# A change to a kernel

A Trainium2 kernel in raw Bass. Each change is traced through the code before it is run; then its result is given, and at the end why.

## The inputs

The reference program's inputs, by name, type and shape:

~~~text
x: float32 [8, 128, 512]
ctx_1024: float32 [8, 2048, 512]
L0_xattn_wq: float32 [512, 512]
L0_xattn_bq: float32 [512]
L0_xattn_wk: float32 [512, 512]
L0_xattn_bk: float32 [512]
L0_xattn_wv: float32 [512, 512]
L0_xattn_bv: float32 [512]
L0_xattn_wo: float32 [512, 512]
L0_xattn_bo: float32 [512]
L0_attn_Wq: float32 [1024, 512]
L0_attn_Wk: float32 [1024, 512]
L0_attn_Wv: float32 [1024, 512]
L0_attn_Wo: float32 [512, 1024]
L0_attn_lq1: float32 [16, 32]
L0_attn_lk1: float32 [16, 32]
L0_attn_lq2: float32 [16, 32]
L0_attn_lk2: float32 [16, 32]
L0_attn_rms_scale: float32 [64]
L0_ffn_gate_w: float32 [512, 8]
L0_ffn_gate_b: float32 [8]
L0_ffn_expert_w: float32 [8, 512, 512]
L0_ffn_expert_b: float32 [8, 512]
~~~

## The kernel

This version passes the check below. Parts that the changes do not touch are left out, as marked.

~~~python
from contextlib import ExitStack
import numpy as np
import concourse.bass as bass
from concourse import mybir
F32 = mybir.dt.float32
F32R = mybir.dt.float32r
BF16 = mybir.dt.bfloat16
ALU = mybir.AluOpType
ACT = mybir.ActivationFunctionType
AX = mybir.AxisListType
RMAX = bass.bass_isa.ReduceOp.max
P = 128
B = 8
D = 512
# ... lines 15 to 17 left out
HD = 32
G = D // P
# ... lines 20 to 30 left out
def product(nc, out, lhs, rhs, first, last):
    nc.tensor.matmul(out, lhs[0], rhs[0], start=first, stop=False)
    nc.tensor.matmul(out, lhs[0], rhs[1], start=False, stop=False)
    return nc.tensor.matmul(out, lhs[1], rhs[0], start=False, stop=last)
def f32(ap):
    return ap.bitcast(F32)
def reached(engine, sem, count):
    if not isinstance(count, int) or count > 0:
        engine.wait_ge(sem, count)
def make_identity(nc, pool, ident, step):
    nc.gpsimd.memset(ident[:, :], 0.0).then_inc(step, 1)
    pool.wait_ge(step, 1)
    nc.gpsimd.affine_select(out=ident[:, :], in_=ident[:, :], compare_op=ALU.not_equal, fill=1.0,
                            base=0, pattern=[[-1, P]], channel_multiplier=1).then_inc(step, 1)
class Shared:
    def __init__(self, nc, ctx):
        def sem(name):
            return ctx.enter_context(nc.semaphore(name))
        self.ident = ctx.enter_context(nc.sbuf_tensor("ident", [P, P], F32))
        self.o_st = ctx.enter_context(nc.sbuf_tensor("b_o", [P, 2, P], F32))
        base = nc.sbuf_base
        ctx.enter_context(nc.sbuf_tensor("arena", [P, 2 * KD * KV], F32))
        side = nc.sbuf_base
        ctx.enter_context(nc.sbuf_tensor("side", [P, KD * KV], F32))
# ... lines 55 to 59 left out
        self.cT = [at(i * QUARTER, f"cT{i}", 2, KD, 512, dt=F32R) for i in range(2)]
# ... lines 61 to 74 left out
        self.woT = [at((2 + i) * KD * D, f"woT{i}", KD, D, dt=F32R, origin=side) for i in range(2)]
        self.v2 = at(0, "v2", B, W2, origin=side)
        self.experts = at(0, "experts_sb", 2, KD, D, origin=side)
        self.q_out = [sem(f"q_out{i}") for i in range(4)]
        self.hi_done = sem("b_hi_done")
        self.split_done = sem("b_split_done")
        self.k_done = sem("b_k_done")
# ... lines 82 to 87 stand in the diff
        self.wo_hi = sem("wo_hi")
        self.wo_lo = sem("wo_lo")
        self.o_in = [sem(f"o_in{i}") for i in range(2)]
        self.wqk_in = [sem(f"wqk_in{i}") for i in range(2)]
        self.Wo_in = sem("Wo_in_s")
        self.expert_in = [sem(f"expert_in{i}") for i in range(2)]
class Norm:
    def __init__(self, nc, ctx, name, parts=((0, B),)):
# ... lines 96 to 103 left out
        self.step = ctx.enter_context(nc.semaphore(f"{name}_step"))
# ... lines 105 to 141 left out
        act.wait_ge(self.step, self.first_step(part + 1) - 5)
        self.nc.scalar.activation(self.root[:, t0:t1], self.veps[:, t0:t1], ACT.Sqrt).then_inc(self.root_ready, 1)
    def apply(self, x, out, t):
        return self.nc.vector.tensor_scalar(out, x, self.mv[:, t, 0:1], self.rstd[:, t:t + 1],
                                            ALU.subtract, ALU.mult)
def key_place(b, g, c):
    return (g * 4 + c if b % 2 == 0 else c * 4 + g) * 512
# ... lines 149 to 154 stand in the diff
    with ExitStack() as ctx:
        def sb(name, shape, dt=F32):
            return ctx.enter_context(nc.sbuf_tensor(name, shape, dt))
        def sem(name):
            return ctx.enter_context(nc.semaphore(name))
        ident, w_sb, wkT, wvT, cT, v = shared.ident, shared.w_sb, shared.wkT, shared.wvT, shared.cT, shared.v
        cin_in = shared.cin_in
# ... lines 162 to 166 left out
        bank = [ctx.enter_context(nc.psum_tensor(f"a_ps{i}", [P, 512], F32)) for i in range(8)]
# ... lines 168 to 172 left out
        full = sem("a_full")
# ... lines 174 to 188 left out
        place = {u: i for i, u in enumerate(order)}
        parts = kT[:, :].rearrange("p (g c d) -> p g c d", g=G, c=4)
        xs = [parts[:, t // 2, 1 + t % 2, :] for t in range(B)]
        RING = len(bank)
# ... lines 193 to 197 left out
        def _(sp):
            def load_context(p, h):
                sp.dma_start(cin[:, h, :, :], ctx_in[0, (2 * p + h) * 2 * P:(2 * p + h + 1) * 2 * P, :]
                             .rearrange("(o p) d -> p o d", p=P)).then_inc(cin_in[h], 16)
            def load_weights(i):
                sp.dma_start(w_sb[i], weights[i][0].rearrange("(o p) d -> p o d", p=P)).then_inc(w_in[i], 16)
            load_weights(0)
            for h in range(2):
                load_context(0, h)
            load_weights(1)
            with nc.allow_non_contiguous_dma(reason="512 numbers"):
                sp.dma_start(bk[:, :], w["bk"].rearrange("(g p) -> p g", p=P)).then_inc(b_in, 16)
                sp.dma_start(bq[:, :], w["bq"].rearrange("(g p) -> p g", p=P)).then_inc(b_in, 16)
# ... lines 211 to 220 stand in the diff
                             q_st[:, n % 4, :].rearrange("p (b t) -> p b t", b=4)).then_inc(q_out[n % 4], 16)
        @block.gpsimd
        def _(pool):
            make_identity(nc, pool, ident, const)
        @block.tensor
        def _(pe):
            def wait_evicted(kind, i, j):
# ... lines 228 to 230 left out
                elif kind == "c":
                    pe.wait_ge(shared.split_done, count)
                elif kind == "x":
                    pe.wait_ge(x_lo, count)
                elif kind == "k":
                    pe.wait_ge(shared.k_done, count)
                elif kind == "v":
# ... lines 238 to 241 left out
            for u, (kind, i, j) in enumerate(order):
                if u >= RING:
                    wait_evicted(*order[u - RING])
                out = bank[u % RING]
                if kind == "w":
                    if j == 0:
                        pe.wait_ge(w_in[i], 16)
                    for o in range(KD):
                        last = nc.tensor.transpose(out[:, o * P:(o + 1) * P], w_sb[i][:, o, j * P:(j + 1) * P],
                                                   ident[:, :])
                elif kind == "c":
                    h, kk = divmod(j, 2)
                    if kk == 0:
                        pe.wait_ge(cin_in[h], 16 * (i + 1))
                    for k in range(2):
                        for o in range(2):
                            last = nc.tensor.transpose(out[:, (2 * k + o) * P:(2 * k + o + 1) * P],
                                                       cin[:, h, o, (2 * kk + k) * P:(2 * kk + k + 1) * P], ident[:, :])
                elif kind == "x":
                    if j == 0:
                        pe.wait_ge(normed, 4 * i + 4)
                    for t in range(4):
                        last = nc.tensor.transpose(out[:, t * P:(t + 1) * P], xs[4 * i + t][:, j * P:(j + 1) * P],
                                                   ident[:, :])
                elif kind == "k":
                    if j == 0:
                        pe.wait_ge(w_lo, counted("w", 0, KD - 1))
                        pe.wait_ge(shared.split_done, counted("c", 0, 3))
                    for k in range(KD):
                        last = product(nc, out[:, :], [a[:, k, j * P:(j + 1) * P] for a in wkT],
                                       [a[:, 0, k, :] for a in cT], k == 0, k == KD - 1)
                elif kind == "v":
                    if j == 0:
                        pe.wait_ge(w_lo, counted("w", 1, KD - 1))
                    for k in range(KD):
                        last = product(nc, out[:, :], [a[:, 0, k, j * P:(j + 1) * P] for a in cT],
# ... lines 278 to 285 left out
                last.then_inc(full, 1)
        @block.scalar
        def _(act):
            for u, (kind, i, j) in enumerate(order):
# ... lines 290 to 293 left out
                act.wait_ge(full, u + 1)
                out = bank[u % RING]
                if kind == "w":
                    nc.scalar.activation(weights[i][1][0][:, j, :], out[:, :], ACT.Copy).then_inc(w_hi, 1)
                elif kind == "c":
                    nc.scalar.activation(context_place(cT[0], i, j), two(out), ACT.Copy).then_inc(shared.hi_done, 1)
                elif kind == "x":
                    nc.scalar.activation(xT[0][:, j, i * 512:(i + 1) * 512], out[:, :], ACT.Copy).then_inc(x_hi, 1)
                elif kind == "k":
# ... lines 303 to 305 left out
                elif kind == "v":
                    nc.scalar.activation(v[:, j * D:(j + 1) * D], out[:, :], ACT.Copy).then_inc(shared.v_done, 1)
# ... lines 308 to 314 left out
        def _(dve):
# ... lines 316 to 322 left out
            for u, (kind, i, j) in enumerate(order):
                if (kind, i, j) == ("w", 1, 2):
                    statistics(0)
                elif (kind, i, j) == ("c", 1, 0):
                    statistics(1)
                elif (kind, i, j) == ("c", 1, 2):
                    norm.vector(dve)
                    norm.done(dve)
                elif (kind, i, j) == ("w", 2, 0):
                    applied(0)
                elif (kind, i, j) == ("w", 2, 2):
                    applied(1)
                count = counted(kind, i, j)
                out = bank[u % RING]
                if kind == "w":
                    hi, lo = [a[:, j, :] for a in weights[i][1]]
                    dve.wait_ge(w_hi, count)
                    nc.vector.tensor_tensor(lo, out[:, :], f32(hi), ALU.subtract).then_inc(w_lo, 1)
                elif kind == "c":
                    hi, lo = [context_place(a, i, j) for a in cT]
                    dve.wait_ge(shared.hi_done, count)
                    nc.vector.tensor_tensor(lo, two(out), f32(hi), ALU.subtract).then_inc(shared.split_done, 1)
                elif kind == "x":
                    hi, lo = [a[:, j, i * 512:(i + 1) * 512] for a in xT]
                    dve.wait_ge(x_hi, count)
                    nc.vector.tensor_tensor(lo, out[:, :], f32(hi), ALU.subtract).then_inc(x_lo, 1)
def cross_attention(nc, x, ctx_in, w, q_d, o_d, cin, kT, shared):
    with ExitStack() as ctx:
        def sb(name, shape, dt=F32):
            return ctx.enter_context(nc.sbuf_tensor(name, shape, dt))
        def sem(name):
            return ctx.enter_context(nc.semaphore(name))
        SLOTS = B * G
        SLOT = 8
        CHUNK = 4
        BUFS = 7
        FIRST, LAST = SLOT, (SLOTS + 4) * SLOT + 3
        ADDS = 2 * CHUNK - 1
        MAXIMA = CHUNK * CHUNK
        TAIL = SLOTS - 4
        def steps(beat, first, every, count):
            n, r = divmod(beat - first, every)
# ... lines 365 to 371 stand in the diff
            return steps(beat, 20, 2, SLOTS * CHUNK)
        def move_step(beat):
            return score_step(beat - 1)
        def turned_slot(beat):
            return steps(beat, 27, SLOT, SLOTS)
        def spread_slot(beat):
            return steps(beat, 28, SLOT, SLOTS)
        def exp_step(beat):
            return steps(beat, 30, 2, SLOTS * CHUNK)
        def value_steps(beat):
            n = steps(beat, 34, 4, SLOTS * CHUNK // 2)
            return () if n is None else (2 * n, 2 * n + 1)
        def sum_slot(beat):
            return steps(beat, 40, SLOT, SLOTS)
        def normal_slot(beat):
            return steps(beat, 40, SLOT, SLOTS)
        BANKS = 3
        RING, BANK, LAST_IN = {}, {}, {}
        def enter(unit, beat):
            banks = BANKS if beat < SLOTS * SLOT else BANKS - 1
            RING[unit] = len(RING)
            BANK[unit] = RING[unit] % banks
            LAST_IN[unit] = after[BANK[unit]]
# ... lines 395 to 402 stand in the diff
            if (s0 := turned_slot(beat)) is not None:
                enter(("M", s0, 0), beat)
            if (s0 := spread_slot(beat)) is not None:
                enter(("B", s0, 0), beat)
        def value_places(b, t):
# ... lines 408 to 414 stand in the diff
        bv = sb("b_bv", [P, G])
        q = sb("b_q", [P, 3, P])
        s = sb("b_s", [P, BUFS, CHUNK, HG * P])
        mx = sb("b_mx", [P, HG, P])
        top = sb("b_top", [P, 2, HG])
        spread = sb("b_spread", [P, HG, P])
        mb = sb("b_mb", [P, HG * P])
        acc = sb("b_acc", [P, 2, HG * P])
        rD = sb("b_rD", [P, P])
        oq = sb("b_oq", [P, P])
        o_st = shared.o_st
        work = [ctx.enter_context(nc.psum_tensor(f"b_work{i}", [P, 512], F32)) for i in range(BANKS)]
# ... lines 427 to 432 stand in the diff
        hi_done, split_done, k_done, v_done = shared.hi_done, shared.split_done, shared.k_done, shared.v_done
        mx_done = sem("b_mx_done")
        s_moved = sem("b_s_moved")
        top_done = sem("b_top_done")
        spread_done = sem("b_spread_done")
        mb_done = sem("b_mb_done")
        s_full = sem("b_s_full")
# ... lines 440 to 450 left out
        def _(sp):
            with nc.allow_non_contiguous_dma(reason="512 numbers"):
                sp.dma_start(bk[:, :], w["bk"].rearrange("(g p) -> p g", p=P)).then_inc(bias_in, 16)
                sp.dma_start(bv[:, :], w["bv"].rearrange("(g p) -> p g", p=P)).then_inc(bias_in, 16)
            for i in range(4):
                sp.wait_ge(shared.q_out[i], 32)
            def load_queries(n):
                b, g = divmod(n, G)
# ... lines 459 to 472 stand in the diff
                    load_queries(n // CHUNK + 3)
                n = normal_slot(beat - 1)
                if n is not None and n < SLOTS - 1:
                    b, g = divmod(n, G)
                    sp.wait_ge(o_done, n + 1)
                    sp.dma_start(o_d[g, b, :, :], o_st[:, n % 2, :]).then_inc(o_out[n % 2], 16)
                if beat == SLOTS * SLOT + 2:
                    sp.wait_ge(work_full, RING["V", SLOTS - 1, CHUNK - 1] + 1)
                    sp.dma_start(shared.wo, w["wo"].rearrange("(o p) d -> p o d", p=P)).then_inc(shared.wo_in, 16)
                    sp.dma_start(shared.x1, x.rearrange("b p d -> p b d")).then_inc(shared.x_in, 16)
                if n == SLOTS - 3:
# ... lines 484 to 488 left out
                if n == SLOTS - 2:
                    for i in range(2):
                        sp.wait_ge(o_out[i], 16 * (SLOTS // 2 - i))
                    for g in range(G - 1):
                        sp.dma_start(shared.o_sb[:, g, B - 1, :], o_d[g, B - 1]).then_inc(shared.o_in[1], 16)
            sp.wait_ge(o_done, SLOTS)
            sp.dma_start(o_d[G - 1, B - 1, :, :], o_st[:, (SLOTS - 1) % 2, :]).then_inc(o_out[(SLOTS - 1) % 2], 16)
        @block.gpsimd
        def _(pool):
            nc.gpsimd.memset(ones[:, :], 1.0).then_inc(const, 1)
            for n in range(TAIL * CHUNK):
                m, c = divmod(n, CHUNK)
# ... lines 501 to 510 left out
                        nc.gpsimd.tensor_tensor(acc[:, :, :], acc[:, :, :], s[:, buf, 2 * i:2 * i + 2, :],
                                                ALU.add).then_inc(sum_done, 1)
        def sums_of(n):
            m, c = divmod(n, CHUNK)
            return m * ADDS + 2 * c + 1
        @block.tensor
        def _(pe):
            pe.wait_ge(const, 1)
# ... lines 519 to 527 stand in the diff
                    elif kind == "M":
                        pe.wait_ge(top_done, m + 1)
                    else:
                        pe.wait_ge(mb_done, m + 1)
# ... lines 532 to 547 stand in the diff
                    pe.wait_ge(split_done, (p + 1) * CHUNK)
                for k in range(KD):
                    last = product(nc, bank[:, :], [a[:, k, g * P:(g + 1) * P] for a in wkT],
                                   [a[:, p % 2, k, :] for a in cT], k == 0, k == KD - 1)
                last.then_inc(work_full, 1)
            def values(p, i):
                bank = bank_of(("V", p, i))
                for k in range(KD):
                    last = product(nc, bank[:, :], [a[:, p % 2, k, i * P:(i + 1) * P] for a in cT],
                                   [a[:, k, :] for a in wvT], k == 0, k == KD - 1)
                last.then_inc(work_full, 1)
            def keys_of(n):
                m, c = divmod(n, CHUNK)
                b, g = divmod(m, G)
                return m, c, key_place(b, g, c)
            def column_scores(n):
# ... lines 564 to 567 left out
                reached(pe, s_moved, n)
# ... lines 569 to 574 left out
            def outputs(n):
                m, c = divmod(n, CHUNK)
                b, g = divmod(m, G)
# ... lines 578 to 591 left out
            def chunk_denominators(n):
# ... lines 593 to 595 left out
                for i in range(CHUNK):
                    for j in range(HG):
                        last = nc.tensor.matmul(work[BANKS - 1][j * HD:(j + 1) * HD, 0:P], ones[:, :],
# ... lines 599 to 605 left out
                        last = nc.tensor.matmul(psO[j * HD:(j + 1) * HD, P:2 * P], ones[:, :],
                                                acc[:, i, j * P:(j + 1) * P], start=i == 0, stop=i == 1)
                last.then_inc(od_full, 1)
            def turn(kind, m, src, ready, count):
                bank = bank_of((kind, m, 0))
                pe.wait_ge(ready, count)
                for j in range(HG):
# ... lines 613 to 620 stand in the diff
                    denominators(m)
                if (n := score_step(beat)) is not None:
                    column_scores(n)
                if (x0 := projected(beat)) is not None:
                    p, u = x0
                    if u < CHUNK:
                        keys(p, u)
                    else:
                        values(p, u - CHUNK)
                if (m := turned_slot(beat)) is not None:
                    turn("M", m, mx, mx_done, (m + 1) * MAXIMA)
                if (m := spread_slot(beat)) is not None:
                    turn("B", m, spread, spread_done, m + 1)
                    if m == SLOTS - 1:
                        pe.wait_ge(shared.wo_in, 16)
                        pe.wait_ge(s_moved, SLOTS * CHUNK)
                        for k in range(KD):
                            for o in range(KD):
                                last = nc.tensor.transpose(psS[:, k, o * P:(o + 1) * P],
                                                           shared.wo[:, o, k * P:(k + 1) * P], ident[:, :])
                            last.then_inc(shared.wo_full, 1)
        @block.scalar
        def _(act):
            act.wait_ge(bias_in, 32)
            for beat in range(FIRST, LAST):
                if beat > FIRST and (x0 := projected(beat - 1)) is not None:
                    p, u = x0
                    b, c = divmod(p, CHUNK)
                    if u < CHUNK:
                        i, bank = RING["K", p, u], work[BANK["K", p, u]]
                        act.wait_ge(work_full, i + 1)
# ... lines 652 to 656 left out
                    else:
                        u -= CHUNK
                        i, bank = RING["V", p, u], work[BANK["V", p, u]]
                        act.wait_ge(work_full, i + 1)
# ... lines 661 to 664 left out
                        if step == P:
                            nc.scalar.activation(v[:, at[0]:at[0] + D], bank[:, :],
                                                 ACT.Copy).then_inc(v_done, 1)
                        else:
                            rows = v.rearrange("p (g r) -> p g r", r=step)
                            if step == D:
                                first = at[0] // D
                                out = rows[:, first:first + G, at[0] % D:at[0] % D + P]
                            else:
                                out = rows[:, :, at[0]:at[0] + P]
                            nc.scalar.activation(out, bank[:, :].rearrange("p (g r) -> p g r", g=G),
                                                 ACT.Copy).then_inc(v_done, 1)
                if (m := spread_slot(beat - 1)) is not None:
                    i, bank = RING["B", m, 0], work[BANK["B", m, 0]]
                    act.wait_ge(work_full, i + 1)
                    reached(act, sub_done, m * CHUNK)
                    nc.scalar.activation(mb[:, :], bank[:, :], ACT.Copy).then_inc(mb_done, 1)
                    if m == SLOTS - 1:
                        for k in range(KD):
# ... lines 684 to 693 stand in the diff
                                         .broadcast_to([P, HG, P]), ACT.Copy).then_inc(spread_done, 1)
                if (n := exp_step(beat)) is not None:
                    act.wait_ge(sub_done, n + 1)
                    part = s[:, n % BUFS, :, :].rearrange("p t n -> p (t n)")
                    nc.scalar.activation(part, part, ACT.Exp, scale=SCALE).then_inc(exp_done, 1)
                if (m := normal_slot(beat)) is not None:
                    g = m % G
# ... lines 701 to 705 left out
                if (n := move_step(beat)) is not None:
                    act.wait_ge(mx_done, CHUNK * (n + 1))
                    if n >= BUFS:
                        act.wait_ge(pv_done, n - BUFS + 1)
                        if (n - BUFS) // CHUNK < TAIL:
                            act.wait_ge(sum_done, sums_of(n - BUFS))
                    nc.scalar.activation(s[:, n % BUFS, :, :].rearrange("p t (j q) -> p t j q", j=HG),
                                         psS[:, :, :].rearrange("p j (t q) -> p t j q", t=CHUNK),
# ... lines 714 to 720 stand in the diff
                    dve.wait_ge(work_full, i + 1)
                    reached(dve, spread_done, m - 1)
                    nc.vector.tensor_reduce(top[:, m % 2, :], bank[:, :].rearrange("p (j k) -> p j k", j=HG),
                                            AX.X, ALU.max).then_inc(top_done, 1)
                if (n := exp_step(beat)) is not None:
                    m, c = divmod(n, CHUNK)
                    dve.wait_ge(s_moved, n + 1)
                    if c == 0:
                        dve.wait_ge(mb_done, m + 1)
                    nc.vector.tensor_tensor(
                        s[:, n % BUFS, :, :], s[:, n % BUFS, :, :],
                        mb[:, :].rearrange("p (o n) -> p o n", o=1).broadcast_to([P, CHUNK, HG * P]),
                        ALU.subtract).then_inc(sub_done, 1)
                if (m := normal_slot(beat)) is not None:
                    if m == SLOTS - 1:
                        for k in range(KD):
                            dve.wait_ge(shared.wo_hi, k + 1)
                            nc.vector.tensor_tensor(shared.woT[1][:, k, :], psS[:, k, :], f32(shared.woT[0][:, k, :]),
                                                    ALU.subtract).then_inc(shared.wo_lo, 1)
                    if m < TAIL:
                        dve.wait_ge(od_full, m + 1)
                    else:
                        dve.wait_ge(pv_done, (m + 1) * CHUNK)
                    sums = psO[:, P:2 * P] if m < TAIL else work[BANKS - 1][:, 0:P]
                    nc.vector.reciprocal(rD[:, :], sums).then_inc(rd_done, 1)
                    dve.wait_ge(rd_done, m + 1)
# ... lines 747 to 756 stand in the diff
                        part = psS[:, :, t * P:(t + 1) * P]
                        if n % CHUNK == 0 and t == 0:
                            nc.vector.tensor_copy(mx[:, :, :], part).then_inc(mx_done, 1)
                        else:
                            dve.wait_ge(mx_done, n * CHUNK + t)
                            nc.vector.tensor_tensor(mx[:, :, :], part, mx[:, :, :], ALU.max).then_inc(mx_done, 1)
def transpose_units(nc, pe, bank, ident, src, blocks, u, full, lo_done):
    for k in range(src.shape[2] // P):
        for o4 in range(blocks // 4):
            if u >= len(bank):
                pe.wait_ge(lo_done, u - len(bank) + 1)
            for o in range(4):
                last = nc.tensor.transpose(bank[u % len(bank)][:, o * P:(o + 1) * P],
                                           src[:, 4 * o4 + o, k * P:(k + 1) * P], ident)
            last.then_inc(full, 1)
            u += 1
    return u
class SelfConstants:
    def __init__(self, nc, ctx):
        def sb(name, shape, dt=F32):
            return ctx.enter_context(nc.sbuf_tensor(name, shape, dt))
# ... lines 778 to 784 left out
def output_projection(nc, w, w_next, o_d, wn, consts, shared):
    with ExitStack() as ctx:
        def sb(name, shape, dt=F32):
            return ctx.enter_context(nc.sbuf_tensor(name, shape, dt))
        def sem(name):
            return ctx.enter_context(nc.semaphore(name))
        ident, o_sb, woT, x1, x1T = shared.ident, shared.o_sb, shared.woT, shared.x1, shared.x1T
# ... lines 792 to 808 left out
        bank = [ctx.enter_context(nc.psum_tensor(f"c_ps{i}", [P, 512], F32)) for i in range(4)]
# ... lines 810 to 812 left out
        full = sem("c_full")
        hi_done = sem("c_hi")
# ... lines 815 to 850 left out
        def _(pe):
            u = 0
            pe.wait_ge(shared.wo_lo, KD)
            for t in range(B):
# ... lines 855 to 857 left out
                reached(pe, lo_done, u - 3)
# ... lines 859 to 861 left out
                last.then_inc(full, 1)
# ... lines 863 to 865 left out
            for half in range(2):
                pe.wait_ge(normed, 4 * half + 4)
                u = transpose_units(nc, pe, bank, ident[:, :], xn[:, 4 * half:4 * half + 4, :], 4, u, full, lo_done)
# ... lines 869 to 873 left out
        def _(act):
            for n, (u, (hi, _)) in enumerate(places()):
                if u == U_X:
                    for part, b0, b1, i in batches:
                        act.wait_ge(shared.o_in[i], 16 * G)
                        for g in range(G):
                            nc.scalar.activation(oT[0][:, g, part], o_sb[:, g, b0:b1, :].rearrange("p b t -> p (b t)"),
                                                 ACT.Copy).then_inc(o_hi, 1)
# ... lines 882 to 884 left out
                act.wait_ge(full, u + 1)
                nc.scalar.activation(hi, bank[u % 4][:, :], ACT.Copy).then_inc(hi_done, 1)
# ... lines 887 to 889 left out
        def _(dve):
            at = list(places())
            def lo(n):
                u, (hi, low) = at[n]
                dve.wait_ge(hi_done, n + 1)
                nc.vector.tensor_tensor(low, bank[u % 4][:, :], f32(hi), ALU.subtract).then_inc(lo_done, 1)
            for i, (part, b0, b1, _) in enumerate(batches):
                for g in range(G):
                    dve.wait_ge(o_hi, i * G + g + 1)
                    nc.vector.tensor_tensor(oT[1][:, g, part], o_sb[:, g, b0:b1, :].rearrange("p b t -> p (b t)"),
                                            f32(oT[0][:, g, part]), ALU.subtract).then_inc(o_lo, 1)
# ... lines 901 to 906 left out
            for t in range(B):
                dve.wait_ge(bo_ready, t + 1)
                dve.wait_ge(full, t + 1)
# ... lines 910 to 913 left out
                if t == 1:
                    dve.wait_ge(lam_exp, 1)
                    nc.vector.tensor_tensor(lam_d[:, :], lam_e[:, 1:2], lam_e[:, 0:1], ALU.subtract).then_inc(lam_step, 1)
                    dve.wait_ge(lam_step, 4)
                    nc.vector.tensor_scalar(lam_diag[:, :], ident[0:HEADS, 0:HEADS], lam_d[:, 0:1], None,
# ... lines 919 to 937 left out
            nc.vector.tensor_copy(consts.ident_b[:, :], ident[:, :])
            nc.vector.tensor_copy(consts.mask_b[:, :, :], mask[:, :].rearrange("p (o n) -> p o n", o=1)
                                  .broadcast_to([P, HG, P]))
class SelfBuffers:
    def __init__(self, nc, ctx, wn_at, shared):
        base = nc.sbuf_base
        ctx.enter_context(nc.sbuf_tensor("wT", [P, 4 * KD * W2], F32))
# ... lines 945 to 961 left out
def self_projections(nc, w, q2_d, k2_d, v2, wn, bufs, consts, shared):
    with ExitStack() as ctx:
        def sb(name, shape, dt=F32):
            return ctx.enter_context(nc.sbuf_tensor(name, shape, dt))
        def sem(name):
            return ctx.enter_context(nc.semaphore(name))
        ident, x1T = shared.ident, shared.x1T
        wT, woT = bufs.wT, bufs.woT
        st = sb("d_st", [P, 4, 512])
        bank = [ctx.enter_context(nc.psum_tensor(f"d_ps{i}", [P, 512], F32)) for i in range(8)]
        w_in = shared.wqk_in
        full = sem("d_full")
        hi_done = sem("d_hi")
# ... lines 975 to 983 left out
        def _(sp):
# ... lines 985 to 988 left out
            sp.wait_ge(full, U_KT)
# ... lines 990 to 999 left out
            sp.wait_ge(full, U_V)
# ... lines 1001 to 1003 left out
        def _(pe):
            def weight(i, u):
                pe.wait_ge(w_in[i % 2], 16 * (i // 2 + 1))
                return transpose_units(nc, pe, bank, ident[:, :], wn[:, i % 2, :, :], KB, u, full, done)
            def heads(r, u, first):
                pe.wait_ge(done, first)
                for blk in range(KB):
                    for half in range(2):
# ... lines 1012 to 1015 left out
                        last.then_inc(full, 1)
# ... lines 1017 to 1024 left out
            u = transpose_units(nc, pe, bank, ident[:, :], shared.Wo, KD, u, full, done)
            pe.wait_ge(done, U_K)
            for t in range(1):
                for half in range(2):
# ... lines 1029 to 1032 left out
                    last.then_inc(full, 1)
                    u += 1
        def places():
            u = n = 0
            for kind, r in (("w", 0), ("w", 1), ("h", 0), ("w", 0), ("h", 1), ("o", 1)):
                for i in range(PU if kind == "h" else TU):
                    if kind == "o":
                        yield u, None, [a[:, i, :] for a in woT]
                    elif kind == "w":
# ... lines 1042 to 1047 left out
        def _(act):
            for u, n, place in places():
                if n is None:
                    act.wait_ge(full, u + 1)
                    nc.scalar.activation(place[0], bank[u % 8][:, :], ACT.Copy).then_inc(hi_done, 1)
        @block.vector
        def _(dve):
            split = 0
            for u, n, place in places():
                if n is None:
                    split += 1
                    dve.wait_ge(hi_done, split)
                    nc.vector.tensor_tensor(place[1], bank[u % 8][:, :], f32(place[0]), ALU.subtract).then_inc(done, 1)
                else:
                    dve.wait_ge(full, u + 1)
                    if n >= 4:
                        dve.wait_ge(st_out[n % 4], 16 * (n // 4))
                    if n < PU:
                        nc.vector.tensor_scalar(place, bank[u % 8][:, :], -SCALE, None, ALU.mult).then_inc(done, 1)
                    else:
                        nc.vector.tensor_copy(place, bank[u % 8][:, :]).then_inc(done, 1)
            for i in range(2):
                u = U_V + i
                dve.wait_ge(full, u + 1)
                nc.vector.tensor_copy(v2[:, i // 2, (i % 2) * 512:(i % 2 + 1) * 512],
                                      bank[u % 8][:, :]).then_inc(done, 1)
def differential_attention_and_experts(nc, w_next, out_d, q2_d, k2_d, v2, bufs, consts, shared, norm):
    with ExitStack() as ctx:
        def sb(name, shape, dt=F32):
            return ctx.enter_context(nc.sbuf_tensor(name, shape, dt))
        def sem(name):
            return ctx.enter_context(nc.semaphore(name))
        N = KB // 2
        ident, x1 = shared.ident, shared.x1
# ... lines 1082 to 1207 left out
        def _(pool):
            def normed(b, hf, i, turned):
                pool.wait_ge(norm_step, b * 12 + (6 * hf - 12))
                if turned:
# ... lines 1212 to 1217 left out
            def root_of_mean(b, hf):
# ... lines 1219 to 1230 left out
                nc.gpsimd.tensor_tensor(nt[:, heads], three[:, heads], nt[:, heads], ALU.subtract).then_inc(norm_step, 1)
# ... lines 1232 to 1249 left out
            for e in range(1, NE):
                r = e % 2
                pool.wait_ge(expert_hi, e + 1)
                nc.gpsimd.tensor_tensor(ws[1][:, r, :, :], shared.experts[:, r, :, :], f32(ws[0][:, r, :, :]),
                                        ALU.subtract).then_inc(expert_lo[r], 1)
        @block.tensor
        def _(pe):
            def masks(b, hf, maps):
                for j in maps:
                    reached(pe, exp_done, b * 8 + (4 * hf + j - 3))
                    nc.tensor.matmul(psS[:, j, :, :], ident_b[:, :], mask_b[:, :, :], start=True, stop=False)
            def scores(b, hf):
                pe.wait_ge(qk_in[hf], b * 32 + 32)
                for u in range(N):
                    for j in range(HG):
                        rows = slice(j * HD, (j + 1) * HD)
                        last = nc.tensor.matmul(psS[:, j, u, :], q2[rows, hf, u, :], k2[rows, hf, u, :],
                                                start=False, stop=u == N - 1)
                last.then_inc(s_full, 1)
            def turn_maps(b, hf, i):
                pe.wait_ge(a_done, b * 4 + (2 * hf + i - 1))
                reached(pe, aT_done, b * 4 + (2 * hf + i - 2))
                for u in range(N):
                    last = nc.tensor.transpose(psA[:, u, :], sm[:, 1 - hf, i, 0, u, :], ident[:, :])
                last.then_inc(a_full, 1)
            def outputs(b, hf, turned):
                p = 1 - hf
                reached(pe, o_copied, b * 2 + (hf - 2))
                if turned:
                    pe.wait_ge(w_lo, b * 2 + (hf - 4))
                for h in range(2):
                    reached(pe, v_done[h], b + (hf - 1))
# ... lines 1282 to 1289 left out
            def turn_outputs(b, hf, back):
# ... lines 1291 to 1293 left out
                for j in range(4):
                    last = nc.tensor.transpose(psO[hf][:, j * P:(j + 1) * P],
                                               on[:, (4 * hf + j) * P:(4 * hf + j + 1) * P], ident[:, :])
                last.then_inc(w_full, 1)
            def project(b, ks):
                if ks[0] % 4 == 0:
                    pe.wait_ge(w_lo, b * 2 + (ks[0] // 4 - 5))
                if ks[0] == 0:
                    reached(pe, v_done[1], min(b, B - 1))
                    reached(pe, x_done, b - 3)
# ... lines 1304 to 1308 left out
            def values(b, h, end):
                if h == 1:
                    pe.wait_ge(v_done[0], b + 1)
                elif end:
                    pe.wait_ge(x_done, b - 2)
                else:
                    reached(pe, v_done[1], b)
# ... lines 1316 to 1319 left out
            def turn_inputs(h, banks):
                pe.wait_ge(normed_in, 4 * h + 4)
                for k in range(KD):
                    for t in range(4):
                        last = nc.tensor.transpose(banks[k][:, t * P:(t + 1) * P],
                                                   xn[:, 4 * h + t, k * P:(k + 1) * P], ident[:, :])
# ... lines 1326 to 1333 left out
            def experts():
                pe.wait_ge(expert_lo[0], 1)
                for n, (kind, e, t) in enumerate(units):
# ... lines 1337 to 1343 left out
                    if (kind, e, t) == ("e", 0, 5):
                        pe.wait_ge(zT_done, 2)
                        for i in range(B):
                            last = nc.tensor.transpose(psW[:, i * NE:(i + 1) * NE], zT[0:NE, i * P:(i + 1) * P],
                                                       ident[0:NE, 0:NE])
                        last.then_inc(z_full, 1)
                    if (kind, e, t) == ("e", 2, 0):
                        pe.wait_ge(z_step, Z_STEPS)
                        for h in range(2):
                            last = nc.tensor.transpose(psW[:, h * P:(h + 1) * P],
                                                       gate[:, 4 * h:4 * h + 4, :].rearrange("p t e -> p (t e)"), ident[:, :])
                        last.then_inc(gateT_full, 1)
                    bank = ring[n % len(ring)]
                    if kind == "e":
                        reached(pe, unit_done, before_unit(n))
# ... lines 1359 to 1364 left out
                    else:
# ... lines 1366 to 1369 left out
                        rows = slice(t * 32, (t + 1) * 32)
                        nc.tensor.matmul(bank, gateT[rows, e, :], bias[rows, :], start=True,
# ... lines 1372 to 1406 left out
        def _(act):
            def batch(b, front, back, out, end):
                if not front and not back and out:
                    norm.scalar(act, 0)
                for hf in range(2):
                    def turned_maps(ago, i):
                        step = 2 * (hf - ago) + i
                        act.wait_ge(a_full, b * 4 + (step + 1))
                        reached(act, pv_done, b * 4 + (step - 1))
                        nc.scalar.activation(aT[:, i, :, :], psA[:, :, :], ACT.Copy).then_inc(aT_done, 1)
                    def exponentials(i):
                        for j in (2 * i, 2 * i + 1):
                            act.wait_ge(low_done, b * 6 + (3 * hf + min(j, 2) + 1))
                            if j % 2 == 0:
                                reached(act, a_full, b * 4 + (2 * hf + i - 3))
# ... lines 1422 to 1430 left out
                    if values_left(b, front) and hf == 1:
                        act.wait_ge(v_full, b * 2 + 1)
                        nc.scalar.activation(v2[:, b + 1, half(0)], psW[:, :], ACT.Copy).then_inc(v_done[0], 1)
                    if front:
                        exponentials(1)
                    if out:
                        act.wait_ge(w_full, b * 2 + (hf - 3))
                        reached(act, y_full, b * 2 + (hf - 5))
                        nc.scalar.activation(oT[0][:, 4 * hf:4 * hf + 4, :].rearrange("p k t -> p (k t)"), psO[hf][:, :],
                                             ACT.Copy, scale=rs[:, 0:1]).then_inc(w_hi, 1)
                    if b == B + 1 and hf == 0:
                        act.wait_ge(v_full, 2 * (B - 1))
                        act.wait_ge(gate_in, 32)
                        nc.scalar.activation(gws[0][:, :, :], gw[:, :, :], ACT.Copy).then_inc(gw_hi, 1)
# ... lines 1445 to 1449 left out
                    if back if hf == 0 else front:
                        act.wait_ge(pv_done, b * 4 + 2 * hf)
                        reached(act, on_done, b * 2 + (hf - 2))
                        nc.scalar.activation(o_sb[:, half(1 - hf)], psO[1 - hf][:, :], ACT.Copy).then_inc(o_copied, 1)
                    if front:
                        turned_maps(0, 0)
            def inputs_hi(h, banks):
                for k in range(KD):
                    act.wait_ge(x_full, 4 * h + k + 1)
                    nc.scalar.activation(xT[0][:, k, half(h)], banks[k], ACT.Copy).then_inc(x_hi, 1)
            def gate_out(h, bank):
                act.wait_ge(zT_full, h + 1)
                nc.scalar.activation(zT[0:NE, half(h)], bank[0:NE, :], ACT.Copy).then_inc(zT_done, 1)
            def split_expert(e):
# ... lines 1464 to 1467 left out
                nc.scalar.activation(ws[0][:, r, :, :].rearrange("p k d -> p (k d)"),
                                     shared.experts[:, r, :, :].rearrange("p k d -> p (k d)"),
                                     ACT.Copy).then_inc(expert_hi, 1)
# ... lines 1471 to 1477 left out
            for e in range(2, NE):
                split_expert(e)
                if e == 3:
                    act.wait_ge(gateT_full, 1)
                    nc.scalar.activation(gateT[:, :, :].rearrange("p h t -> p (h t)"), psW[:, 0:2 * P],
                                         ACT.Copy).then_inc(gateT_done, 1)
        @block.vector
        def _(dve):
# ... lines 1486 to 1501 left out
            def batch(b, front, back, out, end):
                if not front and not back and out:
                    norm.vector(dve, 0)
                for hf in range(2):
                    if end if hf == 0 else out:
                        p = 1 - hf
                        dve.wait_ge(w_hi, b * 2 + (hf - 4))
                        nc.vector.scalar_tensor_tensor(
                            out=oT[1][:, 4 * p:4 * p + 4, :].rearrange("p k t -> p (k t)"), in0=psO[p][:, :],
                            scalar=rs[:, 0:1], in1=f32(oT[0][:, 4 * p:4 * p + 4, :]).rearrange("p k t -> p (k t)"),
                            op0=ALU.mult, op1=ALU.subtract).then_inc(w_lo, 1)
# ... lines 1513 to 1519 left out
                    if back if hf == 0 else front:
                        weigh(b, hf - 1, 1 - hf, 1)
                        reached(dve, norm_step, b * 12 + (6 * hf - 17))
# ... lines 1523 to 1537 left out
                    if b == B + 1 and hf == 0:
# ... lines 1539 to 1542 left out
                        nc.vector.tensor_tensor(gws[1][:, :, :], gw[:, :, :], f32(gws[0][:, :, :]),
                                                ALU.subtract).then_inc(gw_lo, 1)
                    if b == B + 1 and hf == 1:
                        inputs_lo(0, flat)
                        dve.wait_ge(expert_hi, 1)
                        nc.vector.tensor_tensor(ws[1][:, 0, :, :], shared.experts[:, 0, :, :], f32(ws[0][:, 0, :, :]),
                                                ALU.subtract).then_inc(expert_lo[0], 1)
# ... lines 1550 to 1552 left out
            def inputs_lo(h, banks):
                for k in range(KD):
                    dve.wait_ge(x_hi, 4 * h + k + 1)
                    nc.vector.tensor_tensor(xT[1][:, k, half(h)], banks[k], f32(xT[0][:, k, half(h)]),
                                            ALU.subtract).then_inc(x_lo, 1)
# ... lines 1558 to 1576 left out
            nc.vector.tensor_tensor(z[:, :, :], z[:, :, :], over_experts(r1), ALU.subtract).then_inc(z_step, 1)
# ... lines 1578 to 1610 left out
def perceiver_layer(nc, x, ctx_in, wx, wa, wf, out):
# ... lines 1612 to 1615 left out
    with ExitStack() as ctx:
        shared = Shared(nc, ctx)
        with ExitStack() as inner:
            cin = inner.enter_context(nc.sbuf_tensor("cin", [P, 2, 2, D], F32))
            kT = inner.enter_context(nc.sbuf_tensor("b_kT", [P, G * KV], F32))
            queries_and_first_chunk(nc, x, ctx_in, wx, q_d, cin, kT, shared)
            cross_attention(nc, x, ctx_in, wx, q_d, o_d, cin, kT, shared)
# ... lines 1623 to 1651 left out
~~~

## The check

Each version is built for the chip and then run in the instruction-level simulator with its race detector on. The run must end, and the outputs must be finite and agree with the reference within bounds. A version can fail by a data race, a semaphore race, a deadlock, NaN or inf, wrong values, a read of memory that it has not written, or a refusal by the build. The simulator fills memory that was never written with NaN and refuses most reads of bytes that still belong to an earlier tile.

## Change 1, to the kernel above

~~~diff
--- before.py
+++ after.py
@@ -82,6 +82,7 @@
         self.v_done = sem("b_v_done")
         self.o_out = [sem(f"o_out{i}") for i in range(2)]
         self.cin_in = [sem(f"cin_in{i}") for i in range(2)]
+        self.raw_in = [sem(f"raw_in{i}") for i in range(2)]
         self.x_in = sem("x_in")
         self.wo_in = sem("wo_in")
         self.wo_full = sem("wo_full")
@@ -149,6 +150,12 @@
 def context_place(a, p, n):
     h, kk = divmod(n, 2)
     return a[:, p % 2, 2 * kk:2 * kk + 2, h * 2 * P:(h + 1) * 2 * P]
+def load_blocks(sp, ctx_in, cin, raw_in, p, k):
+    rows = ctx_in[p // 4, (p % 4) * 512:(p % 4 + 1) * 512, k * P:(k + 1) * P]
+    blocks = rows.rearrange("(t j) (i c) -> i j t c", j=32, i=4)
+    for i in range(4):
+        sp.dma_start(cin[32 * i:32 * i + 32, 0, k % 2, :].rearrange("j (t c) -> j t c", c=32),
+                     blocks[i]).then_inc(raw_in[k % 2], 16)
 def two(ps):
     return ps[:, :].rearrange("p (k t) -> p k t", k=2)
 def queries_and_first_chunk(nc, x, ctx_in, w, q_d, cin, kT, shared):
@@ -211,10 +218,12 @@
             for g in range(G):
                 sp.dma_start(parts[:, g, 1:3, :], x[2 * g:2 * g + 2].rearrange("b p d -> p b d")).then_inc(x_in[g // 2], 16)
             load_weights(2)
-            for p in range(2):
-                for h in range(2):
-                    sp.wait_ge(full, place["c", p, 2 * h + 1] + 1)
-                    load_context(p + 1, h)
+            for h in range(2):
+                sp.wait_ge(full, place["c", 0, 2 * h + 1] + 1)
+                load_context(1, h)
+            sp.wait_ge(full, place["c", 1, 1] + 1)
+            for k in range(2):
+                load_blocks(sp, ctx_in, cin, shared.raw_in, 2, k)
             for n, (_, half, g) in enumerate(order_of["q"]):
                 sp.wait_ge(q_done, n + 1)
                 sp.dma_start(q_d[g, 4 * half:4 * half + 4].rearrange("b p t -> p b t"),
@@ -365,7 +374,9 @@
             return n if r == 0 and 0 <= n < count else None
         def transposed(beat):
             n = steps(beat, -SLOT, 2, SLOTS * CHUNK)
-            return None if n is None else divmod(n, CHUNK)
+            return None if n is None or n < 2 * CHUNK else divmod(n, CHUNK)
+        def turned_next(beat):
+            return transposed(beat + 2)
         def projected(beat):
             return divmod(beat, SLOT) if 0 <= beat < SLOTS * SLOT else None
         def score_step(beat):
@@ -395,8 +406,6 @@
             after[BANK[unit]] = unit
         after = [None] * BANKS
         for beat in range(FIRST, LAST):
-            if (x0 := transposed(beat)) is not None:
-                enter(("T", *x0), beat)
             if (x0 := projected(beat)) is not None:
                 p0, u0 = x0
                 enter(("KV"[u0 // CHUNK], p0, u0 % CHUNK), beat)
@@ -408,7 +417,7 @@
             c, i = divmod(t, CHUNK)
             first, step = ((t * D, P), (i * CHUNK * D + c * P, D), (c * D + i * P, CHUNK * D))[b % 3]
             return [first + g * step for g in range(G)]
-        ident, cT, v, cin_in = shared.ident, shared.cT, shared.v, shared.cin_in
+        ident, cT, v = shared.ident, shared.cT, shared.v
         wkT, wvT = shared.wkT, shared.wvT
         ones = sb("b_ones", [P, HD])
         bk = sb("b_bk", [P, G])
@@ -427,6 +436,7 @@
         psS = ctx.enter_context(nc.psum_tensor("b_psS", [P, HG, 512], F32))
         psO = ctx.enter_context(nc.psum_tensor("b_psO", [P, 512], F32))
         const = sem("b_const")
+        turned = sem("b_turned")
         bias_in = sem("b_bias_in")
         q_in = [sem(f"b_q_in{i}") for i in range(3)]
         work_full = sem("b_work_full")
@@ -459,14 +469,13 @@
                 sp.dma_start(q[:, n % 3, :], q_d[g, b]).then_inc(q_in[n % 3], 16)
             for n in range(3):
                 load_queries(n)
+            sp.wait_ge(turned, 1)
+            load_blocks(sp, ctx_in, cin, shared.raw_in, 2, 2)
             for beat in range(FIRST, LAST):
-                x0 = transposed(beat - 1)
-                if x0 is not None and x0[1] % 2 == 1 and x0[0] + 1 < SLOTS:
-                    p, h = x0[0] + 1, x0[1] // 2
-                    sp.wait_ge(work_full, RING["T", p - 1, 2 * h + 1] + 1)
-                    first = (p % CHUNK) * 512 + h * 2 * P
-                    sp.dma_start(cin[:, h, :, :], ctx_in[p // CHUNK, first:first + 2 * P, :]
-                                 .rearrange("(o p) d -> p o d", p=P)).then_inc(cin_in[h], 16)
+                if (x0 := turned_next(beat - 1)) is not None and x0[0] * CHUNK + x0[1] + 2 < SLOTS * CHUNK:
+                    u = x0[0] * CHUNK + x0[1]
+                    sp.wait_ge(turned, u - 2 * CHUNK + 1)
+                    load_blocks(sp, ctx_in, cin, shared.raw_in, *divmod(u + 2, CHUNK))
                 n = score_step(beat - 1)
                 if n is not None and n % CHUNK == CHUNK - 1 and n // CHUNK + 3 < SLOTS:
                     sp.wait_ge(s_full, n + 1)
@@ -519,9 +528,7 @@
             def wait_evicted(unit):
                 if unit is not None:
                     kind, m, n = unit
-                    if kind == "T":
-                        pe.wait_ge(split_done, m * CHUNK + n + 1)
-                    elif kind == "K":
+                    if kind == "K":
                         pe.wait_ge(k_done, m * CHUNK + n + 1)
                     elif kind == "V":
                         pe.wait_ge(v_done, m * CHUNK + n + 1)
@@ -532,16 +539,6 @@
             def bank_of(unit):
                 wait_evicted(LAST_IN[unit])
                 return work[BANK[unit]]
-            def transposes(p, n):
-                h, kk = divmod(n, 2)
-                bank = bank_of(("T", p, n))
-                if kk == 0:
-                    pe.wait_ge(cin_in[h], 16 * (p + 1))
-                for k in range(2):
-                    for o in range(2):
-                        last = nc.tensor.transpose(bank[:, (2 * k + o) * P:(2 * k + o + 1) * P],
-                                                   cin[:, h, o, (2 * kk + k) * P:(2 * kk + k + 1) * P], ident[:, :])
-                last.then_inc(work_full, 1)
             def keys(p, g):
                 bank = bank_of(("K", p, g))
                 if g == 0:
@@ -613,8 +610,6 @@
                     last = nc.tensor.transpose(bank[:, j * P:(j + 1) * P], src[:, j, :], ident[:, :])
                 last.then_inc(work_full, 1)
             for beat in range(FIRST, LAST):
-                if (x0 := transposed(beat)) is not None:
-                    transposes(*x0)
                 for n in value_steps(beat):
                     outputs(n)
                 if (m := sum_slot(beat)) is not None and m < TAIL:
@@ -684,10 +679,9 @@
                             act.wait_ge(shared.wo_full, k + 1)
                             nc.scalar.activation(shared.woT[0][:, k, :], psS[:, k, :], ACT.Copy).then_inc(shared.wo_hi, 1)
                 if (x0 := transposed(beat)) is not None:
-                    p, n = x0
-                    i, bank = RING["T", p, n], work[BANK["T", p, n]]
-                    act.wait_ge(work_full, i + 1)
-                    nc.scalar.activation(context_place(cT[0], p, n), two(bank), ACT.Copy).then_inc(hi_done, 1)
+                    p, k = x0
+                    act.wait_ge(turned, (p - 2) * CHUNK + k + 1)
+                    nc.scalar.activation(cT[0][:, p % 2, k, :], cin[:, 1, k % 2, :], ACT.Copy).then_inc(hi_done, 1)
                 if (m := spread_slot(beat)) is not None:
                     act.wait_ge(top_done, m + 1)
                     nc.scalar.activation(spread[:, :, :], top[:, m % 2, :].rearrange("p (j o) -> p j o", o=1)
@@ -714,7 +708,13 @@
                                          ACT.Copy).then_inc(s_moved, 1)
         @block.vector
         def _(dve):
+            def context_turned(p, k):
+                u = (p - 2) * CHUNK + k
+                dve.wait_ge(shared.raw_in[k % 2], 16 * 4 * (u // 2 + 1))
+                reached(dve, split_done, u - 2 + 2 * CHUNK + 1 if u >= 2 else 0)
+                nc.vector.transpose(cin[:, 1, k % 2, :], cin[:, 0, k % 2, :]).then_inc(turned, 1)
             dve.wait_ge(bias_in, 32)
+            context_turned(2, 0)
             for beat in range(FIRST, LAST):
                 if (m := spread_slot(beat)) is not None:
                     i, bank = RING["M", m, 0], work[BANK["M", m, 0]]
@@ -747,10 +747,12 @@
                     reached(dve, o_done, m)
                     nc.vector.tensor_tensor(oq[:, :], psO[:, 0:P], rD[:, :], ALU.mult).then_inc(od_free, 1)
                 if (x0 := transposed(beat)) is not None:
-                    p, n = x0
-                    dve.wait_ge(hi_done, p * CHUNK + n + 1)
-                    nc.vector.tensor_tensor(context_place(cT[1], p, n), two(work[BANK["T", p, n]]),
-                                            f32(context_place(cT[0], p, n)), ALU.subtract).then_inc(split_done, 1)
+                    p, k = x0
+                    dve.wait_ge(hi_done, p * CHUNK + k + 1)
+                    nc.vector.tensor_tensor(cT[1][:, p % 2, k, :], cin[:, 1, k % 2, :], f32(cT[0][:, p % 2, k, :]),
+                                            ALU.subtract).then_inc(split_done, 1)
+                if (x0 := turned_next(beat)) is not None:
+                    context_turned(*x0)
                 if (n := score_step(beat)) is not None:
                     dve.wait_ge(s_full, n + 1)
                     for t in range(CHUNK):
~~~

### Trace

**Step 1. Hunks in order.**
- `Shared` gains the two `raw_in` semaphores.
- `load_blocks` is new: four DMAs fill `cin[32i:32i+32, 0, k % 2, :]`, each adding 16 to `raw_in[k % 2]`.
- First-phase SP: chunk 1 still uses `load_context`. Chunk 2 becomes `load_blocks` for k = 0, 1 after `place["c", 1, 1] + 1`.
- `transposed` drops n < 8, and `turned_next` looks two beats ahead.
- The `T` units leave the ring of `work` banks. `cin_in` is no longer used here, and semaphore `turned` is added.
- SP loads block u+2 after `turned`.
- PE loses `transposes` and the `T` eviction wait.
- ACT copies `cin[:, 1, k % 2, :]` to `cT[0]`.
- DVE gains `context_turned`, and its subtraction now reads `cin`.

**Step 2. Data layout.** `rows` is 512 tokens by 128 features. With `(t j) (i c) -> i j t c`, t runs 16, j 32, i 4 and c 32. Raw byte places are `cin[32i+j, 0, s, 32t+c] = ctx[32t+j, 128k+32i+c]`. Both sides of each DMA are [32, 16, 32] with a contiguous last dim of 128 bytes, and the partition comes from dim 0 alone. The Trainium skill's VectorE page says the transpose works on independent 32×32 blocks. The output is therefore `cin[32i+c, 1, s, 32t+j]`: feature 32i+c, token 32t+j. The old `context_place` put feature block `2*kk+k` in dim 2 and tokens `h*256..` in the last dim, so `cT[.][:, p % 2, k, :]` holds the same thing. Shapes are 128 by 512, both multiples of 32. The skill does not say whether fp32 is excluded. Source and destination are both F32 in SBUF, and nothing printed contradicts the call.

**Step 3. First reuse of `cin`.** Does the new first-phase DMA overwrite live context? PE unit ("c",1,1) is the last reader of `cin[:, 0]` for chunk 1, and it had waited `cin_in[0]` at 32. SP waits `full` past that unit. Slots 0 and 1 of half 0 are then filled. Half 1 stays with ("c",1,2) and ("c",1,3). DVE first writes half 1 in cross attention. Its earlier program waited `hi_done` at 8, which ACT raised after `full` for ("c",1,3). That closes the half 1 case.

**Step 4. Raw slots and counts.**
- Local u=0 waits `raw_in[0]` at 64, and u=1 waits `raw_in[1]` at 64. Both groups come from phase one.
- SP waits `turned` at 1, then loads (2,2), taking `raw_in[0]` to 128. u=2 waits for 128.
- SP beat 9: `turned_next(8)` is n=9, so it waits `turned` at 2 and loads 11=(2,3) into slot 1.
- Beat 11: n=10, waits 3, loads 12=(3,0) into slot 0.
- Middle: n=64 waits 57 and loads (16,2).
- Last: n=125 waits 118 and loads 127. DVE turns 127 at beat 244, u=119, waiting `raw_in[1]` at 64·60=3840, and 60 groups of 64 were issued there.

Four DMAs share one semaphore in flight, which the skill's DMA page warns about. Here the wait needs the whole group's sum, and the next group on that semaphore is issued only after `turned` proves the earlier wait was met. No partial count can satisfy it.

**Step 5. Turned slots.** u reuses the slot of u-2. The wait `u - 2 + 2 * CHUNK + 1` is 9 for u=2, which is the split of global unit 8. That split waited `hi_done` at 9, so ACT's read is over too. ACT waits `turned` at `(p-2)*4+k+1`, giving 1 for (2,0). DVE's own read of its transpose follows through `turned`, ACT, then `hi_done`, so no reliance on same-engine order exists.

**Step 6. Waits lost with `T`.** Previously ACT's wait on the `T` unit also proved that PE had finished `keys` and `values` of chunk p-2, the readers of the same half of `cT`. Can ACT now overwrite `cT[0][:, p % 2, k, :]` too early? Unit (p,0) falls at beat 8p-8. `values(p-2, 3)` is at beat 8(p-2)+7 = 8p-9. At beat 8p-8 ACT first handles `projected(beat - 1)`, exactly V(p-2,3), with `act.wait_ge(work_full, i + 1)`, and only then the copy. MATMULs complete in program order, by the TensorE page, so every earlier product is finished. For p=2 beat 8 is `FIRST` and that branch is skipped. Chunk 0's products belong to phase one, whose ACT loop runs `act.wait_ge(full, u + 1)` for each "v" unit. `cT[1]` is written after `hi_done`, hence after the same wait. For p=31, the copy at beat 240 follows V(29,3) at 239. The lost wait has a substitute.

**Step 7. Ring.** `enter` and PE both go projected, M, B, so `RING` still equals the order of `work_full` increments. Entries before beat 256: 248 K/V, 29 M, 29 B = 306. With the former 120 T units it was 426. Both are multiples of 6, so V(31,3) is last in bank 2 and M(29) enters bank 0 either way. The tail use of `work[BANKS - 1]`, whose waits are partly left out, meets the same last tenant. Around beat 27 the sequence is K2, K3, M, V0, B, V1, V2, V3. V0 needs K2 evicted (ACT beat 27), B needs K3 (ACT beat 28, before `spread`), V1 needs M (DVE beat 28), V3 needs B (ACT beat 29). None depends on a later PE unit.

**Step 8. Deadlock over the new chain.** DVE at beat X needs the load issued at SP beat X-3, which needs `turned` from DVE beat X-4. SP's other waits by then concern `s_full` and `o_done` of beats up to X-4. ACT's copy at beat X needs the turn from beat X-2, and DVE's split at X needs only that copy. PE's `keys(p, 0)` at beat 8p needs the split at 8p-2. Before the loop, `context_turned(2, 0)` needs only the bias and phase-one loads, while SP waits for it after issuing the biases. No cycle appears.

**Step 9. Operands and end.** The subtraction has two SBUF inputs, both starting at partition 0, so the different-quadrant hazard is absent. `hi_done` and `split_done` stand at 8 after phase one, and unit (2,0) waits 9. `cin` is last read at beat 246. `keys(31, 0)` waits `split_done` at 128, and SP's later `wo` load follows V(31,3). Space does not grow. Three semaphores are added, to a total that the printed code does not complete.

**Step 10. Weighing.** No fault was met. The riskiest new access is ACT's write of `cT[0]` without the PE transpose before it. It is closed by `act.wait_ge(work_full, i + 1)` for V(p-2,3) in the same beat. Remaining doubt lies in left-out lines and the builder's acceptance of the fp32 transpose. The forecast is a pass.

Verdict before the run: it passes the check (chance of passing: 86 in 100).

### Result

The version passed the check. It also gave the right result on a Trainium2 chip.

## Why change 1 passed

A near version deadlocked:

~~~text
DeadlockException: Deadlock detected!
simulate(): machine quiescent with 42 timeline(s) still parked — deadlock:
  core 0 I-10794: parked on SemWait { wait: SyncWait { sync_type: semaphore, id: 143, ant_name: Some("b_turned"), wait_mode: sem_ge_imm, wait_value: Some(3), wait_reg: None }, receive_overhead_ns: 8 }
  core 0 I-12759: parked on SemWait { wait: SyncWait { sync_type: semaphore, id: 112, ant_name: Some("raw_in0"), wait_mode: sem_ge_imm, wait_value: Some(128), wait_reg: None }, receive_overhead_ns: 11 }
[cut]
~~~

From that version to this one:

~~~diff
--- before.py
+++ after.py
@@ -470,4 +470,6 @@
             for n in range(3):
                 load_queries(n)
+            sp.wait_ge(turned, 1)
+            load_blocks(sp, ctx_in, cin, shared.raw_in, 2, 2)
             for beat in range(FIRST, LAST):
                 if (x0 := turned_next(beat - 1)) is not None and x0[0] * CHUNK + x0[1] + 2 < SLOTS * CHUNK:
~~~

The easiest break is the start of the raw-block pipeline. `turned_next(beat)` is `transposed(beat + 2)`, so the unit n = 8 falls at beat 6, before `FIRST` = 8. Its turn is therefore issued by hand, as `context_turned(2, 0)`, and the load that this turn should release, (2, 2), needs a hand-issued line too. The lines `sp.wait_ge(turned, 1)` and `load_blocks(sp, ctx_in, cin, shared.raw_in, 2, 2)` supply it.

Without them, `raw_in[0]` holds only the 64 from block (2, 0). The turn of (2, 1) uses `raw_in[1]` and brings `turned` to 2, and SP answers with block (2, 3). DVE then needs `raw_in[0]` at 16 * 4 * 2 = 128 for u = 2, while SP needs `turned` at 2 + 1 = 3 before loading (3, 0) into that slot. The message shows both of these counts: `b_turned` at 3 on I-10794, likely ACT, which waits for the same count before its copy of (2, 2), and `raw_in0` at 128 on I-12759, likely DVE.

The deciding rule comes from the code and is confirmed by the message: each wait must have an increment that does not itself depend on that wait. After the prologue, each load u + 2 follows turn u, so the chain advances to the last block.

The trace in hindsight. The forecast was right. Step 4 decided it: it ran the prologue load, `raw_in[0]` at 128 for u = 2, and the loop loads up to 127, and step 8 closed the chain against a cycle. The pass, on the chip as well, settles the doubts about the fp32 32×32 transpose and the semaphore total. Step 3 relied on the left-out unit order, and step 7 on partly left-out waits for the tail use of `work[BANKS - 1]`. Neither step said what happens if the prologue load is missing.

To carry over. When a load-and-transform pipeline is moved ahead of its loop, list the units whose beats fall before the first beat, and check that every load and every turn for them is issued by hand. Then compare each semaphore's supply with the first loop wait on it.
